# A change to a kernel

A Trainium2 kernel in raw Bass. Each change is traced through the code before it is run; then its result is given, and at the end why.

## The inputs

From the reference program:

~~~python
kernel_name = 'mk_perceiver_d1_seqx_r8_3b6902'
~~~

The reference program's inputs, by name, type and shape:

~~~text
x: float32 [4, 128, 128]
ctx_1024: float32 [4, 2048, 128]
mask_BxSxS2_bk0: bool [4, 128, 2048]
L0_xattn_Wq: float32 [128, 128]
L0_xattn_bq: float32 [128]
L0_xattn_Wk: float32 [128, 128]
L0_xattn_bk: float32 [128]
L0_xattn_Wv: float32 [128, 128]
L0_xattn_bv: float32 [128]
L0_xattn_Wo: float32 [128, 128]
L0_xattn_bo: float32 [128]
L0_ffn_gate_W: float32 [128, 8]
L0_ffn_mlp_W1: float32 [4, 128, 512]
L0_ffn_mlp_b1: float32 [4, 512]
L0_ffn_mlp_W2: float32 [4, 512, 128]
L0_ffn_mlp_b2: float32 [4, 128]
L0_ffn_kan_ln_g0: float32 [4, 128]
L0_ffn_kan_ln_b0: float32 [4, 128]
L0_ffn_kan_sl_W0: float32 [4, 1024, 256]
L0_ffn_kan_sl_b0: float32 [4, 256]
L0_ffn_kan_ln_g1: float32 [4, 256]
L0_ffn_kan_ln_b1: float32 [4, 256]
L0_ffn_kan_sl_W1: float32 [4, 2048, 128]
L0_ffn_kan_sl_b1: float32 [4, 128]
~~~

## The kernel

This version passes the check below. Parts that the changes do not touch are left out, as marked.

~~~python
from contextlib import ExitStack
import concourse.bass as bass
from concourse import mybir
import numpy as np
F32 = mybir.dt.float32
I32 = mybir.dt.int32
U32 = mybir.dt.uint32
U8 = mybir.dt.uint8
BF16 = mybir.dt.bfloat16
ALU = mybir.AluOpType
ACT = mybir.ActivationFunctionType
AX = mybir.AxisListType.X
P = 128
B = 4
H = 8
HD = 16
VW = 32
KEYS = 2048
TILES = KEYS // P
TAIL = 4
HEAD = TILES - TAIL
CREDIT = 1
SBUFS = 3
EPS = 1e-5
NEG = 1e30
EX = 8
E2 = 4
G = 8
GRID = np.linspace(-1.2, 0.2, G).astype(np.float32)
F = 512
F2 = 256
SLOTS = 160
ROUNDS = 4
ROWS = SLOTS * ROUNDS
REST = SLOTS - P
SENT = 6
BQ, BK, G0, B0, SB0, G1, B1, SB1, MB2, MB1, BV, NV = 0, 1, 2, 6, 10, 18, 26, 34, 38, 42, 58, 59
C_ID, C_PM, C_FIRST, C_U, C_IOTA, C_EOFF, C_LT, NC = 0, 128, 136, 136, 264, 264 + SLOTS, 272 + SLOTS, 336 + SLOTS
def layer(nc, x, ctxT, mask, Wqkv, Wo, bo, gateW, KW0, KW1, MW1, MW2, vecs, consts, slots0, pairs0, tokens, out):
    slot_table = nc.dram_tensor("slot_table", [ROWS * EX, 4], U32, kind="Internal").ap()
    y_table = nc.dram_tensor("y_table", [2 * B * P + EX * SLOTS, P], F32, kind="Internal").ap()
    with ExitStack() as ctx:
        def sb(name, shape, dt=F32):
            return ctx.enter_context(nc.sbuf_tensor(name, shape, dt))
        def sem(name):
            return ctx.enter_context(nc.semaphore(name))
        cst = sb("cst", [P, NC])
        vec = sb("vec", [P, NV])
        hvec = sb("hvec", [P, 32])
        wqkv = sb("wqkv", [P, 3, P])
        wq, wk, wv = (wqkv[:, i] for i in range(3))
        bq2 = sb("bq2", [P, 2])
        warm = sb("warm", [P, 1])
        wo = sb("wo", [P, P])
        prod = sb("prod", [P, 2 * B, P])
        woc = sb("woc", [P, P + 1])
        wsum_o = sb("wsum_o", [P, 1])
# ... lines 58 to 75 left out
        xf = sb("xf", [P, B, P])
# ... lines 77 to 135 left out
        slot = sb("slot", [P, 2, EX, 4], U32)
# ... lines 137 to 139 left out
        ARENA = 31440
        arena = sb("arena", [P, ARENA])
        at = [0]
        def part(size, pattern=None, **kw):
            a = arena[:, at[0]:at[0] + size]
            at[0] += size
            return a.rearrange(pattern, **kw) if pattern else a
        S = part(SBUFS * H * TAIL * P, "p (u h k) -> p u h k", u=SBUFS, h=H)
        PT = part(4 * 4 * P, "p (u n) -> p u n", u=4)
        V = part(B * TAIL * H * VW, "p (b t h w) -> p b t h w", b=B, t=TAIL, h=H)
        QM = part(2 * B * P, "p (r b q) -> p r b q", r=2, b=B)
# ... lines 151 to 159 left out
        h_S = part(H * P, "p (h k) -> p h k", h=H)
        h_PT = part(H * P)
        h_Q = part(2 * P, "p (r q) -> p r q", r=2)
        h_oT = part(256)
        xnT = PT[:, 0]
        mask_u8 = mask_f.bitcast(U8).rearrange("p (b k) -> p b k", b=B)
        mask_i32 = mask_f.bitcast(I32).rearrange("p (b t w) -> p b t w", b=B, w=P // 4)
        h_mask_u8 = h_mask.bitcast(U8)
        oT = mask_f[:, 0:B * 256].rearrange("p (b n) -> p b n", b=B)
        on = S[:, 1, 0]
        onT = S[:, 1, 1]
        cxT = S[:, 1, 4]
        h_out = prod[:].rearrange("p (b u) d -> p b (u d)", b=B)
        spare = S[:, 1, 5:8].rearrange("p h (n d) -> p (h n) d", d=P)
        at[0] = 0
        T1 = part(2 * G * 2 * SLOTS, "p (u g c s) -> p u g c s", u=2, g=G, c=2)
        SQ1 = part(2 * G * 2 * (SLOTS + 1), "p (u g c s) -> p u g c s", u=2, g=G, c=2)
        hT = T1[:, 1].rearrange("p g c s -> p (g c s)").rearrange("p (m c s) -> p m c s", m=E2, c=4)
        T0 = T1[:, :, :, 0]
        SQ0 = SQ1[:, :, :, 0]
        onehot = part(4 * B * SLOTS, "p (u i s) -> p u i s", u=4, i=B)
        xe = part(EX * SLOTS, "p (n s) -> p n s", n=EX)
        zs = part(E2 * 2 * SLOTS, "p (n c s) -> p n c s", n=E2, c=2)
        zd = part(E2 * 2 * SLOTS, "p (n c s) -> p n c s", n=E2, c=2)
        zq = part(E2 * 2 * SLOTS, "p (n c s) -> p n c s", n=E2, c=2)
# ... lines 185 to 195 left out
        ident = cst[:, C_ID:C_ID + P]
# ... lines 197 to 205 left out
        AA = ctx.enter_context(nc.psum_tensor("A", [P, 2048], F32))
        A = [AA[:, 0:1024], AA[:, 1024:2048]]
        BANK = [AA[:, j * 512:(j + 1) * 512] for j in range(4)]
        C = [ctx.enter_context(nc.psum_tensor(f"C{i}", [P, 512], F32)) for i in range(2)]
        D = [ctx.enter_context(nc.psum_tensor(f"D{i}", [P, 512], F32)) for i in range(2)]
        OV = D
        KV = [C, C, D, C]
        X = [C[0], C[1]]
        Z = [A[0][:, 0:512], A[0][:, 512:1024]]
        HID = [[a[:, 0:512], a[:, 512:1024]] for a in A]
        MEAN = A[1][:, 0:512]
        VAR = A[1][0:E2, 512:512 + SLOTS]
        Y = [d[:, 0:SLOTS + 1] for d in D]
        YN = X
# ... lines 220 to 302 left out
        mixw_made = sem("mixw_made")
        quad_made = sem("quad_made")
        var2_made = sem("var2_made")
        rstd2_made = sem("rstd2_made")
        coef_made = sem("coef_made")
        rstd3_made = sem("rstd3_made")
        pl = sem("pl")
        term_made = sem("term_made")
        rear_made = sem("rear_made")
        xf_rear = sem("xf_rear")
        xf_made = sem("xf_made")
        x2_made = sem("x2_made")
        lg_ready = sem("lg_ready")
        lg_exp = sem("lg_exp")
        upper16_made = sem("upper16_made")
        lower16_made = sem("lower16_made")
        sel_made = sem("sel_made")
        pos_made = sem("pos_made")
        totals_made = sem("totals_made")
        over_made = sem("over_made")
        dest_made = sem("dest_made")
        sq_ones = sem("sq_ones")
        onehot_made = sem("onehot_made")
        gathered = sem("gathered")
        xe_kept = sem("xe_kept")
        t0_made = sem("t0_made")
        sq0_made = sem("sq0_made")
# ... lines 330 to 339 left out
        scaled = sem("scaled")
# ... lines 341 to 367 left out
        FAR = float(1 << 20)
        def last_round_stored(eng, r):
            eng.wait_ge(round_stored, r)
        def tanh_bias(g):
            return float(-0.5 * GRID[g])
        block = ctx.enter_context(nc.Block())
        def tile_no(b, t):
            return b * TAIL + t
        GROUPED = 2 * B
        STREAMED = HEAD * B
        def load_word(eng):
            eng.wait_ge(word_made, 1)
            return eng.value_load(word_i[0:1, 0:1])
        def rows_kept(r, n):
            return (yn_kept_mlp if n < E2 else yn_kept_kan), r * E2 + n % E2 + 1
        @block.sync
        def _(sp):
# ... lines 385 to 401 left out
                         ).then_inc(rows_cleared, 16)
            word = load_word(sp)
            with sp.If(word > 0):
                for b in range(B):
                    with sp.Fori(0, HEAD) as i:
                        sp.wait_ge(h_kv, CREDIT + i + HEAD * b)
                        sp.wait_ge(h_biased, CREDIT + i + HEAD * b)
                        sp.dma_start(h_ctx, ctxT[b, :, bass.ds(i * P, P)]).then_inc(h_in, 16)
                        sp.dma_start(h_mask_u8, mask[:, b, bass.ds(i * P, P)]).then_inc(h_in, 16)
                sp.wait_ge(h_in, 32 * STREAMED)
            sp.wait_ge(o_tok, B)
            sp.dma_start(kw1, KW1).then_inc(kw1_in, 16)
            def slots_of(row):
                for j, n in ((0, P), (1, REST)):
                    sp.dma_start(slot[0:n, j].rearrange("p e w -> p (e w)"),
                                 slot_table[bass.ds(row + j * P * EX, n * EX), :].rearrange("(p e) w -> p (e w)", e=EX)).then_inc(slots_in, 16)
            sp.wait_ge(slots_put, 32 * B)
            slots_of(0)
            sp.wait_ge(over_made, 1)
            over = sp.value_load(over_i[0:1, 0:1])
            sp.wait_ge(y_stored, 32 * SENT)
            with sp.If(over > 0):
                sp.wait_ge(combined, 2)
                with sp.Fori(1, ROUNDS) as r:
                    last_round_stored(sp, r)
# ... lines 427 to 435 left out
        def _(pool):
# ... lines 437 to 449 left out
            for k, (lo, hi) in enumerate(((0, 1), (1, B))):
                pool.wait_ge(var_ready, hi)
                nc.gpsimd.tensor_scalar(vare[:, lo:hi], mv[:, lo:hi, 1], EPS, None, ALU.add).then_inc(eps_added, 1)
                pool.wait_ge(eps_added, k + 1)
                nc.gpsimd.tensor_tensor(rstd[:, lo:hi], vare[:, lo:hi], mhalf[:, lo:hi], ALU.pow).then_inc(rstd_made, 1)
# ... lines 455 to 474 left out
            pool.wait_ge(pl, 2)
            nc.gpsimd.tensor_scalar(var2[:, 2], var2[:, 2], -EPS, 1.0 + EPS, ALU.mult, ALU.add).then_inc(pl, 1)
            pool.wait_ge(pl, 3)
            nc.gpsimd.tensor_tensor(rstd3[:], var2[:, 2], mhalf[:], ALU.pow).then_inc(rstd3_made, 1)
            nc.gpsimd.tensor_tensor(sd2[:], var2[:, 1], rstd2[:], ALU.mult).then_inc(x2_made, 1)
            pool.wait_ge(slots_cleared, 16)
            pool.wait_ge(dest_made, 1)
            for k in range(2):
                for i in range(B):
                    pool.indirect_dma_start(out=slot_table, out_offset=bass.IndirectOffsetOnAxis(ap=dest[:, k, i:i + 1], axis=0),
                                            in_=pair[:, k, i], in_offset=None).then_inc(slots_put, 16)
            pool.wait_ge(slots_in, 32)
            for e in range(SENT, EX):
                for j, n in ((0, P), (1, REST)):
                    nc.gpsimd.tensor_scalar(own_slot[0:n, e - SENT, j], token_row[0:n, :], token_of[0:n, j, e:e + 1], None, ALU.is_equal
                                            ).then_inc(own_slot_made, 1)
            def scatter_rows(n, stored):
                for j, m in ((0, P), (1, REST)):
                    pool.indirect_dma_start(out=y_table, out_offset=bass.IndirectOffsetOnAxis(ap=slot[0:m, j, n, 0:1], axis=0),
                                            in_=yn[0:m, n, j], in_offset=None).then_inc(stored, 16)
            pool.wait_ge(rows_cleared, 16)
            for n in range(SENT):
                pool.wait_ge(*rows_kept(0, n))
                scatter_rows(n, y_stored)
            pool.wait_ge(over_made, 1)
# ... lines 500 to 513 left out
        def _(act):
# ... lines 515 to 521 left out
            def keep_keys(b):
                act.wait_ge(kv_made, 2 * b + 1)
                act.activation(kT[:, b], KV[b][0][:, :], ACT.Identity, bias=vec[:, BK:BK + 1], scale=1.0
                               ).then_inc(kv_kept, 1)
            def keep_values(b):
                act.wait_ge(kv_made, 2 * b + 2)
                act.activation(V[:, b, :, :, 0:HD], KV[b][1][:, :].rearrange("p (t h w) -> p t h w", t=TAIL, h=H),
                               ACT.Copy).then_inc(kv_kept, 1)
            def keep_keys_values(b):
                keep_keys(b)
                keep_values(b)
# ... lines 533 to 544 left out
            def shift(n, heads=(0, 1)):
                b, u = divmod(n, 2)
                act.wait_ge(heads_max, n + 1)
                for h in (4 * u + j for j in heads):
                    act.activation(S[:, b % SBUFS, h], S[:, b % SBUFS, h], ACT.Identity, bias=nmxb[:, b, h:h + 1], scale=1.0
                                   ).then_inc(shifted_act, 1)
            def exponentials(n, tiles=range(TAIL)):
                for t in tiles:
                    m = n * TAIL + t
                    if m >= 4:
                        act.wait_ge(mixed, m - 3)
                    act.wait_ge(probsT_made, m + 1)
                    act.activation(PT[:, m % 4], C[m % 2][:, :], ACT.Exp).then_inc(probsT_kept, 1)
                    if t < 2 and n + 1 < GROUPED:
                        shift(n + 1, (t,))
# ... lines 560 to 580 left out
            def keep_onT(lo, hi):
                act.wait_ge(onT_made, hi)
                act.activation(onT[:, lo * P:hi * P].rearrange("p (b q) -> p b q", q=P),
                               AA[:, :].rearrange("p (b n) -> p b n", b=B)[:, lo:hi, 256:256 + P],
                               ACT.Identity, bias=vec[:, BV:BV + 1], scale=1.0).then_inc(onT_kept, 1)
# ... lines 586 to 599 left out
            for t in range(B):
                for s in (2, 3):
                    act.activation(prod[:, 2 * t + s - 2], cx[:, t, 0:P], ACT.Copy, scale=coef[:, s, t:t + 1]).then_inc(term_made, 1)
            act.wait_ge(rear_made, 1)
            act.activation(xf[:, 2:4], BANK[2][:, 0:2 * P].rearrange("p (b d) -> p b d", b=2), ACT.Copy).then_inc(xf_rear, 1)
            def residuals():
                act.wait_ge(x2_made, 1)
                act.wait_ge(xf_made, 2 * B)
                act.wait_ge(xf_rear, 1)
                for b in range(B):
                    act.activation(x2[:, b], xf[:, b], ACT.Identity, bias=cx[:, b, P:P + 1], scale=sd2[:, b:b + 1]).then_inc(x2_made, 1)
            def ffn(r, again):
                if again:
                    last_round_stored(act, r)
                def basis0(n):
                    act.wait_ge(xe_kept, r * EX + n + 1)
                    for g in range(G):
                        if g % 4 == 0 and n >= 2:
                            act.wait_ge(sq0_made, r * 8 + 2 * (n - 2) + g // 4 + 1)
                        i = act.activation(T0[:, n % 2, g], xe[:, n], ACT.Tanh, bias=tanh_bias(g))
                        if g % 4 == 3:
                            i.then_inc(t0_made, 1)
                def hidden(m):
                    for c in range(4):
                        k = 4 * m + c
                        act.wait_ge(hid_made, r * 8 + k // 2 + 1)
                        if k == 0:
                            act.wait_ge(sq0_made, r * 8 + 8)
                        act.activation(hT[:, m, c], HID[m % 2][c // 2][:, c % 2 * SLOTS:(c % 2 + 1) * SLOTS], ACT.Gelu,
                                       bias=vec[:, MB1 + k:MB1 + k + 1], scale=1.0).then_inc(hid_kept, 1)
                def basis1(n):
                    act.wait_ge(u1_made, r * E2 + n + 1)
                    if n == 1:
                        act.wait_ge(y_made, r * EX + E2)
                    for g in range(G):
                        if g % 2 == 0 and n >= 2:
                            act.wait_ge(sq1_made, r * 16 + 4 * (n - 2) + g // 2 + 1)
                        i = act.activation(T1[:, n % 2, g], zs[:, n], ACT.Tanh, bias=tanh_bias(g))
                        if g % 2 == 1:
                            i.then_inc(t1_made, 1)
                def rows_out(n):
                    act.wait_ge(yn_made, r * EX + n + 1)
                    act.wait_ge(slots_in, r * 32 + 32)
                    act.activation(yn[:, n, 0], YN[n % 2][:, 0:P], ACT.Copy, scale=weight[:, 0, n:n + 1])
                    act.activation(yn[0:REST, n, 1], YN[n % 2][0:REST, P:2 * P], ACT.Copy, scale=weight[0:REST, 1, n:n + 1]
                                   ).then_inc(yn_kept_kan, 1)
# ... lines 646 to 670 left out
        def _(pe):
            mm = nc.tensor.matmul
            pe.sem_inc(h_kv, CREDIT)
            def keys(b):
                pe.wait_ge(ctx_in[b], 16)
                mm(KV[b][0][:, :], wk[:], ctx_t[:, b], start=True, stop=True).then_inc(kv_made, 1)
            def values(b):
                for t in range(TAIL):
                    last = mm(KV[b][1][:, t * P:(t + 1) * P], ctx_t[:, b, t * P:(t + 1) * P], wv[:], start=True, stop=True)
                last.then_inc(kv_made, 1)
            def features(b):
                pe.wait_ge(xn_made, b + 1)
                nc.tensor.transpose(D[0][:, b * P:(b + 1) * P] if b else BANK[0][:, 0:P], xn[:, b], ident).then_inc(xnT_made, 1)
            pe.wait_ge(ones_made, 1)
            for _ in range(10):
# ... lines 686 to 695 left out
            def scores(b, u):
                if 2 * b + u:
                    pe.wait_ge(scores_kept, 2 * b + u)
                if b == 0:
                    pe.wait_ge(qm_first, u + 1)
                elif u == 0:
                    pe.wait_ge(qm_last, 2)
                pe.wait_ge(kv_kept, 2 * b + 1)
                for j in range(4):
                    last = mm(BANK[j], QM[32 * j:32 * j + 32, u, b], kT[32 * j:32 * j + 32, b], start=True, stop=True)
                last.then_inc(scores_made, 1)
            def open_sums(b):
                mm(OV[b % 2][:, 0:256], zeros16[:, 0:P], zeros16[:, 0:256], start=True, stop=True, skip_group_check=True
                   ).then_inc(ov_zeroed, 1)
            def mix_heads(sums, g, v, probsT):
                for j in range(4):
                    last = mm(sums[VW * j:VW * (j + 1), g * P:(g + 1) * P], v[:, 4 * g + j],
                              probsT[:, j * P:(j + 1) * P], start=False, stop=True, skip_group_check=True)
                return last
            def transposes(m):
                n, t = divmod(m, TAIL)
                b, g = divmod(n, 2)
                if t == 0:
                    pe.wait_ge(shifted_dve, 2 * n + 2)
                    pe.wait_ge(shifted_act, 2 * n + 2)
                if m >= 2:
                    pe.wait_ge(probsT_kept, m - 1)
                for j in range(4):
                    last = nc.tensor.transpose(C[m % 2][:, j * P:(j + 1) * P], S[:, b % SBUFS, 4 * g + j, t * P:(t + 1) * P], ident)
                last.then_inc(probsT_made, 1)
            def mix(m):
                n, t = divmod(m, TAIL)
                b, g = divmod(n, 2)
                if g == 0 and t == 0:
                    if b >= 2:
                        pe.wait_ge(oT_kept, b - 1)
                    open_sums(b)
                pe.wait_ge(probsT_kept, m + 1)
                mix_heads(OV[b % 2], g, V[:, b, t], PT[:, m % 4]).then_inc(mixed, 1)
            def tiles(n):
                for m in range(n * TAIL, (n + 1) * TAIL):
                    transposes(m)
                    if m >= 2:
                        mix(m - 2)
            def to_queries(b):
                pe.wait_ge(oT_kept, b + 1)
                for g in range(2):
                    last = nc.tensor.transpose(BANK[b][:, g * P:(g + 1) * P], oT[:, b, g * P:(g + 1) * P], ident)
                last.then_inc(o_tok, 1)
# ... lines 745 to 810 left out
            def to_features(b):
                pe.wait_ge(on_made, b + 1)
                nc.tensor.transpose(BANK[b][:, 256:256 + P], on[:, b * P:(b + 1) * P], ident).then_inc(onT_made, 1)
            def project(b):
                pe.wait_ge(onT_kept, max(1, b))
                mm(BANK[b][:, 0:P + 1], onT[:, b * P:(b + 1) * P], woc[:], start=True, stop=True).then_inc(proj_made, 1)
            def tile(m):
                transposes(m)
                mix(m - 2)
# ... lines 820 to 852 left out
            pe.wait_ge(cx_made, B)
            nc.tensor.transpose(C[1][:, 0:P], cx[:, B - 1, 0:P], ident).then_inc(cxT_made, 1)
            pe.wait_ge(cxT_kept, 2)
            mm(D[0][:, (B - 1) * EX:B * EX], cxT[:, (B - 1) * P:], gate[:], start=True, stop=True).then_inc(gates_made, 1)
# ... lines 857 to 866 left out
            for t in range(B):
                pe.wait_ge(term_made, 2 * t + 2)
                last = mm(BANK[2][:, 0:2 * P], ident, prod[:, 2 * t:2 * t + 2].rearrange("p s d -> p (s d)"), start=(t == 0), stop=(t == B - 1))
            last.then_inc(rear_made, 1)
            pe.wait_ge(row_w_made, 1)
            pe.wait_ge(spread_w_made, 1)
            def ffn(r, again):
                if again:
                    last_round_stored(pe, r)
                def gather(n):
                    if n >= 2:
                        pe.wait_ge(xe_kept, r * EX + n - 1)
                    for i in range(B):
                        pe.wait_ge(onehot_made, (r * EX + n) * B + i + 1)
                        if n == 0 and i < 2 and not again:
                            pe.wait_ge(xf_made, 2 * B - 1 + i)
                        if n == 0 and i == 2 and not again:
                            pe.wait_ge(xf_rear, 1)
                        last = mm(X[n % 2][:, 0:SLOTS], xf[:, i], onehot[:, n % 4, i], start=(i == 0), stop=(i == B - 1))
                    last.then_inc(gathered, 1)
                def layer0(n):
                    if n >= 2:
                        pe.wait_ge(z_kept, r * E2 + n - 1)
                    for c in range(2):
                        if c == 1 and n >= 2:
                            variances(n - 2)
                        for g in range(G):
                            if c == 0 and g % 4 == 0:
                                pe.wait_ge(sq0_made, r * 8 + 2 * n + g // 4 + 1)
                            last = mm(Z[n % 2][:, c * (SLOTS + 1):(c + 1) * (SLOTS + 1)], kw0[:, n, g, c * P:(c + 1) * P],
                                      SQ0[:, n % 2, g], start=(g == 0), stop=(g == G - 1))
                    last.then_inc(z_made, 1)
                def means(n):
                    pe.wait_ge(z_kept, r * E2 + n + 1)
                    if n:
                        pe.wait_ge(zd_made, r * E2 + n)
                    for c in range(2):
                        last = mm(MEAN[:, 0:SLOTS], mean_w[:], zs[:, n, c], start=(c == 0), stop=(c == 1))
                    last.then_inc(mean_made, 1)
                def variances(n):
                    pe.wait_ge(zq_made, r * E2 + n + 1)
                    for c in range(2):
                        last = mm(VAR, row_w[:, n], zq[:, n, c], start=(n == 0 and c == 0), stop=(n == E2 - 1 and c == 1))
                    if n == E2 - 1:
                        last.then_inc(vars_made, 1)
                def spread(n):
                    if n == 0:
                        pe.wait_ge(inverse_made, r + 1)
                        pe.wait_ge(xe_kept, r * EX + EX)
                    if n >= 2:
                        pe.wait_ge(scaled, r * E2 + n - 1)
                    mm(X[n % 2][:, 0:SLOTS], spread_w[:, n], rsd, start=True, stop=True).then_inc(spread_made, 1)
                def up(m):
                    pe.wait_ge(xe_kept, r * EX + E2 + m + 1)
                    if m == 1:
                        pe.wait_ge(vars_kept, r + 1)
                    for c in range(4):
                        if m >= 2 and c % 2 == 0:
                            pe.wait_ge(hid_kept, r * 16 + 4 * (m - 2) + c + 2)
                        last = mm(HID[m % 2][c // 2][:, c % 2 * SLOTS:(c % 2 + 1) * SLOTS], mw1[:, m, c * P:(c + 1) * P], xe[:, E2 + m],
                                  start=True, stop=True)
                        if c % 2:
                            last.then_inc(hid_made, 1)
                def down(m):
                    if m >= 2:
                        pe.wait_ge(yT_kept, r * EX + m - 1)
                    for c in range(4):
                        pe.wait_ge(hid_kept, r * 16 + 4 * m + c + 1)
                        last = mm(Y[m % 2][:, 0:SLOTS], mw2[:, m, c], hT[:, m, c], start=(c == 0), stop=(c == 3))
                    last.then_inc(y_made, 1)
                def layer1(n):
                    pe.wait_ge(yT_kept, r * EX + E2 + n - 1)
                    for g in range(G):
                        if g == 2:
                            to_rows(E2 + n - 1)
                        if g % 2 == 0:
                            pe.wait_ge(sq1_made, r * 16 + 4 * n + g // 2 + 1)
                        for c in range(2):
                            last = mm(Y[n % 2], kw1[:, n, c, g], SQ1[:, n % 2, g, c],
                                      start=(g == 0 and c == 0), stop=(g == G - 1 and c == 1))
                    last.then_inc(y_made, 1)
                def to_rows(n):
                    pe.wait_ge(yT_kept, r * EX + n + 1)
                    if n >= 2:
                        pe.wait_ge(*rows_kept(r, n - 2))
                    else:
                        pe.wait_ge(scaled, r * E2 + E2)
                    nc.tensor.transpose(YN[n % 2][:, 0:P], yT[:, n % 2, 0:P], ident)
                    nc.tensor.transpose(YN[n % 2][0:REST, P:2 * P], yT[:, n % 2, P:SLOTS], ident).then_inc(yn_made, 1)
                gather(0)
                gather(1)
                for n in range(E2):
                    layer0(n)
                    if n:
                        means(n - 1)
                    gather(n + 2)
                means(3)
                variances(2)
                gather(6)
                variances(3)
                pe.wait_ge(z_kept, r * E2 + E2)
                up(0)
                gather(7)
                up(1)
                spread(0)
                spread(1)
                down(0)
                spread(2)
                spread(3)
                up(2)
                down(1)
                up(3)
                to_rows(0)
                down(2)
                to_rows(1)
                down(3)
                to_rows(2)
                pe.wait_ge(kw1_in, 16)
                for n in range(E2):
                    layer1(n)
                def combine(e, j, half):
                    pe.wait_ge(own_slot_made, 2 * (e - SENT) + j + 1)
                    pe.wait_ge(*rows_kept(r, e))
                    m = REST if j else P
                    for i in (2 * half, 2 * half + 1):
                        last = mm(BANK[half][:, i % 2 * P:(i % 2 + 1) * P], own_slot[0:m, e - SENT, j, i * P:(i + 1) * P], yn[0:m, e, j],
                                  start=False, stop=True, skip_group_check=True)
                    return last
                if not again:
                    pe.wait_ge(hid_kept, 16)
                    for half in range(2):
# ... lines 998 to 1015 left out
        def _(dve):
# ... lines 1017 to 1020 left out
            def own(ins):
                count[0] += 1
                ins.then_inc(dv, 1)
            def own_done():
                dve.wait_ge(dv, count[0])
# ... lines 1026 to 1036 left out
            def normed(blocks):
                dve.wait_ge(rstd_made, 2 if blocks[0] else 1)
                for b in blocks:
                    v.tensor_scalar(xn[:, b], xs[:, b], mv[:, b, 0:1], rstd[:, b:b + 1], ALU.subtract, ALU.mult).then_inc(xn_made, 1)
            def keep_xnT(n, lo, hi):
                dve.wait_ge(xnT_made, hi)
                v.tensor_copy(xnT[:, lo * P:hi * P], (D[0] if lo else BANK[0])[:, lo * P:hi * P]).then_inc(xnT_kept, 1)
            dve.wait_ge(var_ready, 1)
            normed((0,))
            dve.wait_ge(vec_in, 16)
            dve.wait_ge(ident_in, 16)
            v.tensor_scalar(bq2[:], parity, vec[:, BQ:BQ + 1], None, ALU.mult).then_inc(bq_made, 1)
            keep_xnT(0, 0, 1)
            dve.wait_ge(var_ready, B)
# ... lines 1051 to 1065 left out
            def shift(b, u):
                n = 2 * b + u
                dve.wait_ge(scores_kept, n + 1)
                four = slice(4 * u, 4 * u + 4)
                v.tensor_scalar(nmxb[:, b, four], mx0[:, b, four], -1.0, None, ALU.mult).then_inc(heads_max, 1)
                dve.wait_ge(heads_max, n + 1)
                for h in (4 * u + 2, 4 * u + 3):
                    v.tensor_scalar(S[:, b % SBUFS, h], S[:, b % SBUFS, h], nmxb[:, b, h:h + 1], None, ALU.add).then_inc(shifted_dve, 1)
            def keep_sums(b):
                dve.wait_ge(mixed, 2 * TAIL * (b + 1))
                dve.wait_ge(ov_zeroed, b + 1)
                v.tensor_copy(oT[:, b], OV[b % 2][:, 0:256]).then_inc(oT_kept, 1)
# ... lines 1078 to 1088 left out
            own_done()
            v.tensor_scalar(flags[:], flags[:], 0.0, None, ALU.is_gt).then_inc(flags_made, 1)
            dve.wait_ge(flags_made, 1)
            own(v.tensor_tensor(notwipe[:], flags[:, 0], flags[:, 1], ALU.max))
# ... lines 1093 to 1110 left out
            own_done()
            v.tensor_scalar(woc[:, 0:P], wo[:], woc[:, P:], None, ALU.subtract).then_inc(woc_made, 1)
            keep_scores(3, 1)
            shift(3, 1)
            word = load_word(dve)
            def wide(ap, n):
                return ap.unsqueeze(2).broadcast_to([P, H, n])
            otok = AA[:, :].rearrange("p (b n) -> p b n", b=B)[:, :, 0:256].rearrange("p b (h w) -> p b h w", w=VW)
            def join_head(b):
                dve.wait_ge(o_tok, b + 1)
                v.tensor_tensor(otok[:, b], otok[:, b], wide(h_fall[:, 0, b], VW), ALU.mult).then_inc(h_joined, 1)
                dve.wait_ge(h_joined, 2 * b + 3)
                v.tensor_tensor(otok[:, b], otok[:, b], h_out[:, b].rearrange("p (h w) -> p h w", w=VW), ALU.add).then_inc(h_joined, 1)
                dve.wait_ge(h_joined, 2 * b + 4)
            with dve.If(word > 0):
                v.memset(h_out, 0.0).then_inc(h_queries, 1)
                for b in range(B):
# ... lines 1128 to 1131 left out
                    with dve.Fori(0, HEAD) as i:
# ... lines 1133 to 1156 left out
                        dve.wait_ge(h_bound, i * 2 + 2 * done + 2)
                v.tensor_scalar(h_nm[:], mx0[:], -1.0, None, ALU.mult).then_inc(h_both, 1)
                dve.wait_ge(h_both, 1)
                v.tensor_tensor(h_nm[:], h_nm[:], nmxh[:], ALU.min).then_inc(h_joined, 1)
# ... lines 1161 to 1168 left out
            def divided(b):
                dve.wait_ge(o_tok, b + 1)
                with dve.If(word > 0):
                    join_head(b)
                own(v.reciprocal(rden[:, b], otok[:, b, :, HD]))
                own_done()
                v.tensor_tensor(on[:, b * P:(b + 1) * P].rearrange("p (h w) -> p h w", w=HD), otok[:, b, :, 0:HD],
                                rden[:, b].unsqueeze(2).broadcast_to([P, H, HD]), ALU.mult).then_inc(on_made, 1)
            def centred(b):
                dve.wait_ge(proj_made, b + 1)
                v.scalar_tensor_tensor(cx[:, b], BANK[b][:, 0:P + 1], notwipe[:, b:b + 1], xba[:, b], ALU.mult, ALU.add).then_inc(cx_made, 1)
            def products(*pairs):
                for s, t in pairs:
                    dve.wait_ge(cx_made, t + 1)
                    own(v.tensor_tensor_reduce(spare[:, s + t * (t + 1) // 2], cx[:, s, 0:P], cx[:, t, 0:P], 1.0, 0.0, ALU.mult, ALU.add, gram[:, s, t:t + 1]))
# ... lines 1184 to 1195 left out
            v.tensor_copy(lower16[:], cst[:, C_LT:C_LT + EX * EX]).then_inc(lower16_made, 1)
            v.tensor_copy(spread_w[:], ident[0:E2, 0:E2].unsqueeze(2).broadcast_to([E2, E2, P])).then_inc(spread_w_made, 1)
            own(v.tensor_scalar(hvec[:, 0:8], vec[:, G0:G0 + 8], 0.5, None, ALU.mult))
            own(v.tensor_scalar(hvec[:, 8:24], vec[:, G1:G1 + 16], 0.5, None, ALU.mult))
# ... lines 1200 to 1218 left out
            own_done()
            def by_row(ap):
                return ap.unsqueeze(2).broadcast_to([P, B, B])
            def by_column(ap):
                return ap.unsqueeze(1).broadcast_to([P, B, B])
            dve.wait_ge(rstd1_made, 1)
# ... lines 1225 to 1263 left out
            own_done()
            v.tensor_scalar(sel[:], rank[:], 1.5, None, ALU.is_lt).then_inc(sel_made, 1)
            def blended(t):
                for s in range(2):
                    if t == 0:
                        ins = v.tensor_scalar(xf[:, s], cx[:, 0, 0:P], coef[:, s, 0:1], None, ALU.mult)
                    else:
                        dve.wait_ge(xf_made, 2 * t + s - 1)
                        ins = v.scalar_tensor_tensor(xf[:, s], cx[:, t, 0:P], coef[:, s, t:t + 1], xf[:, s], ALU.mult, ALU.add)
                    ins.then_inc(xf_made, 1)
            dve.wait_ge(coef_made, 1)
            blended(0)
# ... lines 1276 to 1285 left out
            def gate_logits():
                dve.wait_ge(rstd2_made, 1)
                own(v.tensor_tensor(lgs[:], lgr[:], rstd2[:].unsqueeze(2).broadcast_to([P, B, EX]), ALU.mult))
                own_done()
                own(v.tensor_reduce(lgm[:], lgs[:], AX, ALU.max))
                own_done()
                v.tensor_tensor(lgd[:], lgs[:], lgm[:].unsqueeze(2).broadcast_to([P, B, EX]), ALU.subtract).then_inc(lg_ready, 1)
            def route_weights():
                dve.wait_ge(totals_made, 1)
                own(v.tensor_reduce(cmax[:], D[0][0:1, 64:64 + EX], AX, ALU.max))
                own_done()
                v.tensor_scalar(over_i[:], cmax[:], float(SLOTS), None, ALU.is_gt).then_inc(over_made, 1)
                own(v.scalar_tensor_tensor(dtmp[:, 0], sel[:], -FAR, rowid[:], ALU.mult, ALU.add))
                own(v.tensor_tensor(dtmp[:, 1], rowid[:], sel[:], ALU.mult))
# ... lines 1300 to 1320 left out
            def ffn(r, again, off):
                mine = [0]
                def step(ins):
                    mine[0] += 1
                    ins.then_inc(fv, 1)
                def step_done(back=0):
                    dve.wait_ge(fv, off + (mine[0] - back))
# ... lines 1328 to 1331 left out
                def choose(n):
                    e = E2 + n if n < E2 else n - E2
                    if n >= 4:
                        dve.wait_ge(gathered, r * EX + n - 3)
                    for i in range(B):
                        if n < E2:
                            ins = v.tensor_scalar(onehot[:, n % 4, i], iota1, posm[:, i, e:e + 1], rstd3[:, i:i + 1], ALU.is_equal, ALU.mult)
                        else:
                            ins = v.tensor_scalar(onehot[:, n % 4, i], iota1, posm[:, i, e:e + 1], None, ALU.is_equal)
                        ins.then_inc(onehot_made, 1)
                def keep_tokens(n):
                    dve.wait_ge(gathered, r * EX + n + 1)
                    if n < E2:
                        ins = v.tensor_scalar(xe[:, n], X[n % 2][:, 0:SLOTS], hvec[:, n:n + 1], hvec[:, 4 + n:5 + n],
                                              ALU.mult, ALU.add)
                    else:
                        ins = v.tensor_copy(xe[:, n], X[n % 2][:, 0:SLOTS])
                    ins.then_inc(xe_kept, 1)
                def squares0(n, gs=(0, 4)):
                    for g in gs:
                        dve.wait_ge(t0_made, r * 8 + 2 * n + g // 4 + 1)
                        if n >= 2 and g == 0:
                            dve.wait_ge(z_made, r * E2 + n - 1)
                        t = T0[:, n % 2, g:g + 4]
                        v.tensor_tensor(SQ0[:, n % 2, g:g + 4, 0:SLOTS], t, t, ALU.mult).then_inc(sq0_made, 1)
                def keep_z(n):
                    dve.wait_ge(z_made, r * E2 + n + 1)
                    z = Z[n % 2][:, 0:2 * (SLOTS + 1)].rearrange("p (c s) -> p c s", c=2)
                    step(v.tensor_tensor(cz[:, n], z[:, :, SLOTS], vec[:, SB0 + 2 * n:SB0 + 2 * n + 2], ALU.add))
                    step_done()
                    step(v.tensor_scalar(zs[:, n, 0], z[:, 0, 0:SLOTS], -1.0, cz[:, n, 0:1], ALU.mult, ALU.add))
                    v.tensor_scalar(zs[:, n, 1], z[:, 1, 0:SLOTS], -1.0, cz[:, n, 1:2], ALU.mult, ALU.add).then_inc(z_kept, 1)
                def centre(n):
                    dve.wait_ge(mean_made, r * E2 + n + 1)
                    v.tensor_tensor(zd[:, n], zs[:, n], MEAN[:, 0:SLOTS].unsqueeze(1).broadcast_to([P, 2, SLOTS]), ALU.subtract
                                    ).then_inc(zd_made, 1)
                    dve.wait_ge(zd_made, r * E2 + n + 1)
                    v.tensor_tensor(zq[:, n], zd[:, n], zd[:, n], ALU.mult).then_inc(zq_made, 1)
                def keep_vars():
                    dve.wait_ge(vars_made, r + 1)
                    v.tensor_scalar(var, VAR, EPS, None, ALU.add).then_inc(vars_kept, 1)
                def invert():
                    dve.wait_ge(std_made, r + 1)
                    v.reciprocal(rsd, var).then_inc(inverse_made, 1)
                def scale(n):
                    dve.wait_ge(spread_made, r * E2 + n + 1)
                    v.tensor_tensor(zq[:, n], zd[:, n], X[n % 2][:, 0:SLOTS].unsqueeze(1).broadcast_to([P, 2, SLOTS]), ALU.mult
                                    ).then_inc(scaled, 1)
                def affine(n):
                    dve.wait_ge(scaled, r * E2 + n + 1)
                    for c in range(2):
                        k = 2 * n + c
                        ins = v.tensor_scalar(zs[:, n, c], zq[:, n, c], hvec[:, 8 + k:9 + k], hvec[:, 16 + k:17 + k], ALU.mult, ALU.add)
                        if c == 0:
                            step(ins)
                        else:
                            step_done()
                            ins.then_inc(u1_made, 1)
                def squares1(n, gs=range(G)):
                    for g in gs[::2]:
                        dve.wait_ge(t1_made, r * 16 + 4 * n + g // 2 + 1)
                        if g == 0 and n >= 2:
                            dve.wait_ge(y_made, r * EX + E2 + n - 1)
                        if g == 0 and n == 0:
                            dve.wait_ge(z_made, r * E2 + E2)
                        for c in range(2):
                            t = T1[:, n % 2, g:g + 2, c]
                            ins = v.tensor_tensor(SQ1[:, n % 2, g:g + 2, c, 0:SLOTS], t, t, ALU.mult)
                        ins.then_inc(sq1_made, 1)
                def keep_y(n):
                    dve.wait_ge(y_made, r * EX + n + 1)
                    if n >= 2:
                        dve.wait_ge(yn_made, r * EX + n - 1)
                    y = Y[n % 2]
                    if n < E2:
                        v.tensor_scalar(yT[:, n % 2], y[:, 0:SLOTS], vec[:, MB2 + n:MB2 + n + 1], None, ALU.add).then_inc(yT_kept, 1)
                    else:
                        k = n - E2
                        step(v.tensor_tensor(cy[:, k:k + 1], y[:, SLOTS:SLOTS + 1], vec[:, SB1 + k:SB1 + k + 1], ALU.add))
                        step_done()
                        v.tensor_scalar(yT[:, n % 2], y[:, 0:SLOTS], -1.0, cy[:, k:k + 1], ALU.mult, ALU.add).then_inc(yT_kept, 1)
                def rows_out(n):
                    dve.wait_ge(yn_made, r * EX + n + 1)
                    dve.wait_ge(slots_in, r * 32 + 32)
                    v.tensor_scalar(yn[:, n, 0], YN[n % 2][:, 0:P], weight[:, 0, n:n + 1], None, ALU.mult)
                    v.tensor_scalar(yn[0:REST, n, 1], YN[n % 2][0:REST, P:2 * P], weight[0:REST, 1, n:n + 1], None, ALU.mult
                                    ).then_inc(yn_kept_mlp, 1)
                choose(0)
                choose(1)
                if not again:
                    gate_logits()
                keep_tokens(0)
                choose(2)
                squares0(0, (0,))
                keep_tokens(1)
                squares0(0, (4,))
                squares0(1)
                choose(3)
                if not again:
                    route_weights()
                for n in range(E2):
                    keep_z(n)
                    if n:
                        centre(n - 1)
                    keep_tokens(n + 2)
                    if n + 2 < E2:
                        squares0(n + 2)
                    if n < 3:
                        choose(n + 4)
                    if n == 2:
                        choose(7)
                centre(3)
                keep_tokens(6)
                keep_vars()
                invert()
                keep_tokens(7)
                scale(0)
                scale(1)
                affine(0)
                scale(2)
                scale(3)
                affine(1)
                keep_y(0)
                keep_y(1)
                rows_out(0)
                affine(2)
                keep_y(2)
                rows_out(1)
                squares1(0, range(0, 2))
                keep_y(3)
                rows_out(2)
                squares1(0, range(2, 8))
                affine(3)
                squares1(1)
# ... lines 1466 to 1498 left out
def constants():
    c = np.zeros((P, NC), np.float32)
    p = np.arange(P)
    c[:, C_ID:C_ID + P] = np.eye(P)
    c[:, C_U:C_U + P] = p[:, None] < p[None, :]
    c[:, C_PM:C_PM + 2] = float(HD) ** -0.5 * (p[:, None] // HD % 2 == np.arange(2)[None, :])
    c[:, C_IOTA:C_IOTA + SLOTS] = 1 + np.arange(SLOTS)
    c[:, C_EOFF:C_EOFF + EX] = np.arange(EX)
    e = np.arange(EX)
    c[:, C_LT:C_LT + EX * EX] = (e[None, :] < e[:, None]).reshape(-1)
    return c
def slot_rows(row, token):
    r = np.zeros((len(row), 4), np.uint32)
    r[:, 0] = row
    r[:, 2] = np.asarray(token, np.float32).view(np.uint32)
    return r
def arrays_of(i):
    def a(name):
        return np.asarray(i[name])
    order = np.arange(P).reshape(2, 4, HD).transpose(1, 0, 2).reshape(P)
    rows = [a("L0_xattn_bq")[order].reshape(1, P), a("L0_xattn_bk")[order].reshape(1, P), a("L0_ffn_kan_ln_g0"), a("L0_ffn_kan_ln_b0"),
            a("L0_ffn_kan_sl_b0").reshape(-1, P), a("L0_ffn_kan_ln_g1").reshape(-1, P), a("L0_ffn_kan_ln_b1").reshape(-1, P),
            a("L0_ffn_kan_sl_b1"), a("L0_ffn_mlp_b2"), a("L0_ffn_mlp_b1").reshape(-1, P),
            a("L0_xattn_bv").reshape(1, P)]
    return {
        "x": a("x").transpose(1, 0, 2),
        "ctxT": a("ctx_1024").transpose(0, 2, 1),
        "mask": a("mask_BxSxS2_bk0").transpose(1, 0, 2),
        "Wqkv": np.stack([a("L0_xattn_Wq")[:, order], a("L0_xattn_Wk")[:, order], a("L0_xattn_Wv")], 1),
        "Wo": a("L0_xattn_Wo"),
        "bo": a("L0_xattn_bo"),
        "gateW": a("L0_ffn_gate_W"),
        "KW0": a("L0_ffn_kan_sl_W0").reshape(E2, P, G, F2).transpose(1, 0, 2, 3),
        "KW1": a("L0_ffn_kan_sl_W1").reshape(E2, 2, P, G, P).transpose(2, 0, 1, 3, 4),
        "MW1": a("L0_ffn_mlp_W1").transpose(1, 0, 2),
        "MW2": a("L0_ffn_mlp_W2").reshape(E2, 4, P, P).transpose(2, 0, 1, 3),
        "vecs": np.concatenate(rows, 0).T,
        "consts": constants(),
        "slots0": slot_rows(2 * B * P + np.arange(ROWS * EX) % (EX * SLOTS), np.full(ROWS * EX, -1.0)),
        "pairs0": slot_rows(np.arange(2 * B * P).reshape(2, P, B).transpose(0, 2, 1).reshape(-1), np.arange(2 * B * P) % (B * P)).reshape(2, B, P, 4).transpose(2, 0, 1, 3),
        "tokens": np.arange(B * P, dtype=np.float32).reshape(1, B * P),
    }
def build(nc, arrays):
    args = []
    for name, value in arrays.items():
        args.append(nc.dram_tensor(name, value.shape, mybir.dt.from_np(value.dtype), kind="ExternalInput").ap())
    out = nc.dram_tensor("out", (B, P, P), F32, kind="ExternalOutput").ap()
    args[2] = args[2].bitcast(U8) if args[2].dtype != U8 else args[2]
    layer(nc, *args, out.rearrange("b q d -> q b d"))
def kernel(**inputs):
    import concourse.bacc as bacc
    from concourse.bass_utils import run_bass_kernel_spmd
    arrays = {k: np.ascontiguousarray(v) for k, v in arrays_of(inputs).items()}
    nc = bacc.Bacc("TRN2", target_bir_lowering=False, num_devices=1)
    build(nc, arrays)
    r = run_bass_kernel_spmd(nc, [arrays], core_ids=[0])
    return r.results[0]["out"]
~~~

## The check

Each version is built for the chip and then run in the instruction-level simulator with its race detector on. The run must end, and the outputs must be finite and agree with the reference within bounds. A version can fail by a data race, a semaphore race, a deadlock, NaN or inf, wrong values, a read of memory that it has not written, or a refusal by the build. The simulator fills memory that was never written with NaN and refuses most reads of bytes that still belong to an earlier tile.

## Change 1, to the kernel above

~~~diff
--- before.py
+++ after.py
@@ -34,10 +34,12 @@
 ROWS = SLOTS * ROUNDS
 REST = SLOTS - P
 SENT = 6
+FETCH = 6
 BQ, BK, G0, B0, SB0, G1, B1, SB1, MB2, MB1, BV, NV = 0, 1, 2, 6, 10, 18, 26, 34, 38, 42, 58, 59
 C_ID, C_PM, C_FIRST, C_U, C_IOTA, C_EOFF, C_LT, NC = 0, 128, 136, 136, 264, 264 + SLOTS, 272 + SLOTS, 336 + SLOTS
 def layer(nc, x, ctxT, mask, Wqkv, Wo, bo, gateW, KW0, KW1, MW1, MW2, vecs, consts, slots0, pairs0, tokens, out):
     slot_table = nc.dram_tensor("slot_table", [ROWS * EX, 4], U32, kind="Internal").ap()
+    x_table = nc.dram_tensor("x_table", [B * P, P], F32, kind="Internal").ap()
     y_table = nc.dram_tensor("y_table", [2 * B * P + EX * SLOTS, P], F32, kind="Internal").ap()
     with ExitStack() as ctx:
         def sb(name, shape, dt=F32):
@@ -169,6 +171,7 @@
         on = S[:, 1, 0]
         onT = S[:, 1, 1]
         cxT = S[:, 1, 4]
+        fetched = prod[:, 0:2 * (EX - FETCH)].rearrange("p (e j) d -> p e j d", j=2)
         h_out = prod[:].rearrange("p (b u) d -> p b (u d)", b=B)
         spare = S[:, 1, 5:8].rearrange("p h (n d) -> p (h n) d", d=P)
         at[0] = 0
@@ -312,6 +315,8 @@
         xf_rear = sem("xf_rear")
         xf_made = sem("xf_made")
         x2_made = sem("x2_made")
+        xf_stored = sem("xf_stored")
+        fetched_in = [sem(f"fetched_in{k}") for k in range(EX - FETCH)]
         lg_ready = sem("lg_ready")
         lg_exp = sem("lg_exp")
         upper16_made = sem("upper16_made")
@@ -411,6 +416,9 @@
                 sp.wait_ge(h_in, 32 * STREAMED)
             sp.wait_ge(o_tok, B)
             sp.dma_start(kw1, KW1).then_inc(kw1_in, 16)
+            sp.wait_ge(xf_made, 8)
+            sp.wait_ge(xf_rear, 1)
+            sp.dma_start(x_table.rearrange("(b p) d -> p b d", p=P), xf[:]).then_inc(xf_stored, 16)
             def slots_of(row):
                 for j, n in ((0, P), (1, REST)):
                     sp.dma_start(slot[0:n, j].rearrange("p e w -> p (e w)"),
@@ -484,6 +492,12 @@
                     pool.indirect_dma_start(out=slot_table, out_offset=bass.IndirectOffsetOnAxis(ap=dest[:, k, i:i + 1], axis=0),
                                             in_=pair[:, k, i], in_offset=None).then_inc(slots_put, 16)
             pool.wait_ge(slots_in, 32)
+            pool.wait_ge(xf_stored, 16)
+            pool.wait_ge(rear_made, 1)
+            for n in range(FETCH, EX):
+                for j, m in ((0, P), (1, REST)):
+                    pool.indirect_dma_start(out=fetched[0:m, n - FETCH, j], out_offset=None, in_=x_table,
+                                            in_offset=bass.IndirectOffsetOnAxis(ap=slot[0:m, j, n - E2, 3:4], axis=0)).then_inc(fetched_in[n - FETCH], 16)
             for e in range(SENT, EX):
                 for j, n in ((0, P), (1, REST)):
                     nc.gpsimd.tensor_scalar(own_slot[0:n, e - SENT, j], token_row[0:n, :], token_of[0:n, j, e:e + 1], None, ALU.is_equal
@@ -877,13 +891,18 @@
                     if n >= 2:
                         pe.wait_ge(xe_kept, r * EX + n - 1)
                     for i in range(B):
-                        pe.wait_ge(onehot_made, (r * EX + n) * B + i + 1)
+                        pe.wait_ge(onehot_made, (r * EX + n) * B + i + 1 - (B * (EX - FETCH) if again else 0))
                         if n == 0 and i < 2 and not again:
                             pe.wait_ge(xf_made, 2 * B - 1 + i)
                         if n == 0 and i == 2 and not again:
                             pe.wait_ge(xf_rear, 1)
                         last = mm(X[n % 2][:, 0:SLOTS], xf[:, i], onehot[:, n % 4, i], start=(i == 0), stop=(i == B - 1))
                     last.then_inc(gathered, 1)
+                def fetch(n):
+                    pe.wait_ge(scaled, n - E2 + 1)
+                    pe.wait_ge(fetched_in[n - FETCH], 32)
+                    nc.tensor.transpose(X[n % 2][:, 0:P], fetched[:, n - FETCH, 0], ident)
+                    nc.tensor.transpose(X[n % 2][:, P:SLOTS], fetched[0:REST, n - FETCH, 1], ident[0:REST, 0:REST]).then_inc(gathered, 1)
                 def layer0(n):
                     if n >= 2:
                         pe.wait_ge(z_kept, r * E2 + n - 1)
@@ -912,7 +931,7 @@
                 def spread(n):
                     if n == 0:
                         pe.wait_ge(inverse_made, r + 1)
-                        pe.wait_ge(xe_kept, r * EX + EX)
+                        pe.wait_ge(xe_kept, r * EX + EX if again else FETCH)
                     if n >= 2:
                         pe.wait_ge(scaled, r * E2 + n - 1)
                     mm(X[n % 2][:, 0:SLOTS], spread_w[:, n], rsd, start=True, stop=True).then_inc(spread_made, 1)
@@ -962,17 +981,22 @@
                     gather(n + 2)
                 means(3)
                 variances(2)
-                gather(6)
+                if again:
+                    gather(6)
                 variances(3)
                 pe.wait_ge(z_kept, r * E2 + E2)
                 up(0)
-                gather(7)
+                if again:
+                    gather(7)
                 up(1)
                 spread(0)
                 spread(1)
                 down(0)
                 spread(2)
                 spread(3)
+                if not again:
+                    fetch(6)
+                    fetch(7)
                 up(2)
                 down(1)
                 up(3)
@@ -1436,20 +1460,25 @@
                     keep_tokens(n + 2)
                     if n + 2 < E2:
                         squares0(n + 2)
-                    if n < 3:
+                    if n < (3 if again else 2):
                         choose(n + 4)
-                    if n == 2:
+                    if n == 2 and again:
                         choose(7)
                 centre(3)
-                keep_tokens(6)
+                if again:
+                    keep_tokens(6)
                 keep_vars()
                 invert()
-                keep_tokens(7)
+                if again:
+                    keep_tokens(7)
                 scale(0)
                 scale(1)
                 affine(0)
                 scale(2)
                 scale(3)
+                if not again:
+                    keep_tokens(6)
+                    keep_tokens(7)
                 affine(1)
                 keep_y(0)
                 keep_y(1)
@@ -1511,6 +1540,7 @@
     r = np.zeros((len(row), 4), np.uint32)
     r[:, 0] = row
     r[:, 2] = np.asarray(token, np.float32).view(np.uint32)
+    r[:, 3] = np.maximum(token, 0)
     return r
 def arrays_of(i):
     def a(name):
~~~

### Trace

1. Hunks in the diff's order.
- `FETCH = 6`; new DRAM `x_table` of 512 rows by 128.
- `fetched`: view of `prod[:, 0:4]`, shape [128, 2, 2, 128].
- Semaphores `xf_stored`, `fetched_in[0..1]`.
- SP: waits `xf_made` 8 and `xf_rear` 1, stores `xf`, then runs the slot loads.
- Pool: four indirect gathers from `x_table` through word 3 of `slot`, columns 2 and 3.
- PE: `gather` subtracts 8 from its `onehot_made` count when `again`; new `fetch(n)` into X = C banks; `spread(0)` threshold 6 in round 0; gathers 6 and 7 only when `again`, fetches after `spread(3)`.
- DVE: `choose(6)` and `choose(7)` only when `again`; `keep_tokens(6)` and `(7)` after `scale(3)` in round 0.
- Host: `r[:, 3] = np.maximum(token, 0)`.

2. Does word 3 name the right row? In `pairs0` the token is `np.arange(1024) % 512`, laid out (k, b, p) before the transpose, so entry (p, k, b) holds b*128+p. The store is `x_table.rearrange("(b p) d -> p b d")` from `xf[p, b, d]`, so row b*128+p is that token. Cleared slots have token -1.0, hence 0, a valid row. The float array assigned into uint32 converts without trouble. The load of `pair`, and which words the kernel rewrites in it, are left out; the printed lines use word 0 as destination and the host puts the token float in word 2.

3. Is the expert right? `choose(n)` for n=6 takes e = n-E2 = 2, and 3 for n=7. The gather uses `slot[0:m, j, n - E2, 3:4]`, columns 2 and 3. MLP outputs leave as n=0..3 with `slot[0:m, j, n, 0:1]`, and `down(2)` uses `hT` from `xe[:, E2 + 2]`. The indices agree. No rstd3 scale is lost, because `choose` scales only for n < E2.

4. Is the slot order right? `iota1` starts at 1, so column s is position s+1. The slot load puts row j*128+p in partition p, half j. The transpose of `fetched[:, k, 0]` gives X columns 0..127, and the transpose of 32 rows with `ident[0:REST, 0:REST]` gives [128, 32] in columns 128..159. All 160 columns that `keep_tokens` reads are written. Both operands start at partition 0, are fp32 in SBUF, and the output is a PSUM bank. Each transpose overwrites, so clearing bits in the bank does no harm.

5. Empty slots formerly held zero columns and now hold token 0's row. Do they reach the output? Their word 0 is `2*B*P + ...`, past the 1024 token rows, and their word 1 is 0, apparently the weight. For experts 6 and 7 `own_slot` compares with -1, but those are KAN experts and are not fetched. The value is finite and is dumped.

6. Who owns `prod` at the gather? ACT writes it under `term_made`, PE reads all eight blocks with a wait per pair, and the last matmul raises `rear_made`. Pool has `pool.wait_ge(rear_made, 1)`, so both the ACT writes and PE reads are over. `h_out` is last read in `join_head`, and the chain through `on_made`, `cx_made` and the coefficients precedes ACT's products. Unwritten partitions 32..127 of half 1 are never read. A later use of `prod` in left-out lines cannot be judged.

7. DMA completion. `x_table` is one DMA of 16 and Pool waits for 16. `xf[:, 0:2]` is final at `xf_made` 8 (two per t, four t), `xf[:, 2:4]` at `xf_rear` 1, both waited on by SP. `slot` is complete at `slots_in` 32, its full total for round 0. Each `fetched_in[k]` gets two DMAs, total 32, and PE waits for 32, so no partial count can satisfy it. The skill's DMA page demands the completion semaphore between dependent DMAs, and it is there. The casting rule does not arise, fp32 to fp32.

8. Does a later round overwrite `slot` while offsets are read? SP goes on only after `combined` 2, made by PE; PE earlier waited for both `fetched_in`. Ordered.

9. C banks in round 0. Before the spreads, X[0] was last filled by gather(4), X[1] by gather(5). `spread(0)` now waits for `xe_kept` 6, so both are read. `spread(2)` waits `scaled` 1, `spread(3)` 2. `fetch(6)` waits `scaled` 3, so scale(2) has left C[0]; `fetch(7)` waits 4, so scale(3) has left C[1]. `keep_tokens(6)` waits `gathered` 7 and reads C[0] while fetch(7) writes C[1]: different banks.

10. The old threshold of 8 also protected `to_rows(0)`, which writes C[0]. Is it still guarded? PE runs `up(2)` with `xe_kept` 7 and `up(3)` with 8 before `to_rows(0)`. Those waits close it for both banks.

11. Counts. Round 0 raises `onehot_made` 6*4 = 24. Round 1, n=0, i=0: (8)*4+1-8 = 25, right. Round 1, n=7, i=3: 64-8 = 56 = 24+32. Round 3 begins at 96+1-8 = 89 = 24+64+1. `gathered` still rises 8 per round (one increment per fetch), `xe_kept` too. Round 0 DVE chooses 0..3, then 4 at n=0 and 5 at n=1; a later round adds 6 and 7 at n=2. Onehot buffers 0 and 1 are reused in round 1 after gather(4) and (5), seen by `keep_tokens`.

12. Can it lock? PE at `fetch(6)` needs scale(2), which needs spread(2), issued earlier; DVE reaches `keep_tokens(6)` only after scale(3), whose spread(3) also precedes fetch(6). Pool's gathers need SP's slot loads, which need `slots_put` from Pool's earlier scatters and `dest_made`, made from `route_weights` before DVE's n loop (its last lines are left out). SP's new waits need `blended` and ACT's rear copy, both before ffn. `down(0)` needs only `hidden(0)`. `affine(0)` still precedes the moved reads, so the `u1_made` 1 that ACT's `basis1(0)` waits for does not depend on them; `basis1(1)` waits for `y_made` 4, after affine(1), and no fetch depends on it. ACT's order of calls is left out, but affine(1) now trails only PE work that waits on no later ACT step.

13. Space and build. No SBUF grows. Three semaphores are added; the total cannot be formed from printed lines. Offsets are U32 [m, 1] as in `scatter_rows`, destinations [m, 128], source row 128 wide.

14. Weighing: no fault was found in the printed lines. The riskiest new access is PE's write of the C banks in `fetch`, closed by `pe.wait_ge(scaled, n - E2 + 1)` before and `xe_kept` 8 in `up(3)` after. What remains are the hidden uses of `prod`, of `pair` word 3, and the semaphore total. The forecast is a pass.

Verdict before the run: it passes the check (chance of passing: 83 in 100).

### Result

The version passed the check.

## Why change 1 passed

A near version failed with a semaphore race:

~~~text
SemaphoreRace: PE (I-1775) waits for semaphore $199 fetched_in >= 32, which can be met by Pool (I-288) (incremented it to 16), Pool (I-291) (incremented it to 32) and also by Pool (I-294) (incremented it to 48), Pool (I-297) (incremented it to 64): on hardware the wait may pass after either.
~~~

From that version to this one:

~~~diff
--- before.py
+++ after.py
@@ -317,5 +317,5 @@
         x2_made = sem("x2_made")
         xf_stored = sem("xf_stored")
-        fetched_in = sem("fetched_in")
+        fetched_in = [sem(f"fetched_in{k}") for k in range(EX - FETCH)]
         lg_ready = sem("lg_ready")
         lg_exp = sem("lg_exp")
@@ -498,5 +498,5 @@
                 for j, m in ((0, P), (1, REST)):
                     pool.indirect_dma_start(out=fetched[0:m, n - FETCH, j], out_offset=None, in_=x_table,
-                                            in_offset=bass.IndirectOffsetOnAxis(ap=slot[0:m, j, n - E2, 3:4], axis=0)).then_inc(fetched_in, 16)
+                                            in_offset=bass.IndirectOffsetOnAxis(ap=slot[0:m, j, n - E2, 3:4], axis=0)).then_inc(fetched_in[n - FETCH], 16)
             for e in range(SENT, EX):
                 for j, n in ((0, P), (1, REST)):
@@ -901,5 +901,5 @@
                 def fetch(n):
                     pe.wait_ge(scaled, n - E2 + 1)
-                    pe.wait_ge(fetched_in, 32 * (n - FETCH + 1))
+                    pe.wait_ge(fetched_in[n - FETCH], 32)
                     nc.tensor.transpose(X[n % 2][:, 0:P], fetched[:, n - FETCH, 0], ident)
                     nc.tensor.transpose(X[n % 2][:, P:SLOTS], fetched[0:REST, n - FETCH, 1], ident[0:REST, 0:REST]).then_inc(gathered, 1)
~~~

The place most easily broken is the completion count of the four Pool gathers into `fetched`. Each block is filled by two DMAs of 16, and PE must know that block 0 has landed while block 1's gathers may be in flight.

The near version used one semaphore and waited for `32 * (n - FETCH + 1)`. Its message says the wait for 32 can be met by I-288 and I-291, and also by I-294 and I-297. Those four fit the two gathers of n=6 and the two of n=7 in issue order. The DMA page gives the reason: up to 16 engines finish independently, so two DMAs in flight on one semaphore can fill the count before the earlier one has landed.

Here `.then_inc(fetched_in[n - FETCH], 16)` gives each block its own semaphore, whose whole total is 2*16 = 32, and `pe.wait_ge(fetched_in[n - FETCH], 32)` asks for exactly that total. No partial count can meet it. The gathers sit outside the round loop's printed code, so each semaphore is used once.

The rule is in both the message and the skill page. Among what orders the other new accesses are `rear_made`, `xf_stored` 16, `scaled` 3 and 4, and the `xe_kept` waits of `up(2)` and `up(3)`.

The trace in hindsight. The forecast was right. Step 7 decided it: two DMAs per semaphore, total 32, "so no partial count can satisfy it".

Step 12 holds in "`down(0)` needs only `hidden(0)`": its four matmuls wait for `hid_kept` 1 to 4, which are the four increments of `hidden(0)`. `hidden(0)` in turn waits for `hid_made` 1 and 2, from `up(0)`, and for `sq0_made` 8; both come from earlier work, so no lock follows.

The recounts of steps 9 to 11 hold: `scaled` 3 and 4, `onehot_made` 25, 56 and 89.

Steps 2, 6, 12 and 13 left doubts over the load of `pair`, later uses of `prod`, ACT's call order and the semaphore total. The pass settles them for the build and the simulator; a chip run is not run.

To carry over. When a change adds several DMAs that a consumer awaits in parts, check that each awaited part has its own semaphore and that the wait equals the full total raised on it while they may be in flight, or that each increment a wait does not count is ordered after that wait or after the increments it counts.
